# A change to a kernel

A Trainium2 kernel in raw Bass. Each change is traced through the code before it is run; then its result is given, and at the end why.

## The inputs

The reference program's inputs, by name, type and shape:

~~~text
x: float32 [1250, 1024]
src: int32 [20000]
dst: int32 [20000]
L0_gnn_ln_in_g: float32 [1024]
L0_gnn_ln_in_b: float32 [1024]
L0_gnn_W1: float32 [1024, 512]
L0_gnn_b1: float32 [512]
L0_gnn_W2: float32 [512, 256]
L0_gnn_b2: float32 [256]
L0_gnn_layer_Wa: float32 [3, 256, 256]
L0_gnn_layer_ba: float32 [3, 256]
L0_gnn_layer_Wb: float32 [3, 256, 256]
L0_gnn_layer_bb: float32 [3, 256]
L0_gnn_layer_ng: float32 [3, 256]
L0_gnn_layer_nb: float32 [3, 256]
L0_gnn_Wd1: float32 [256, 512]
L0_gnn_bd1: float32 [512]
L0_gnn_Wd2: float32 [512, 1024]
L0_gnn_bd2: float32 [1024]
L0_gnn_out_g: float32 [1024]
L0_gnn_out_b: float32 [1024]
L1_gnn_W_self0: float32 [1024, 1024]
L1_gnn_W_neigh0: float32 [1024, 1024]
L1_gnn_b0: float32 [1024]
L1_gnn_W_self1: float32 [1024, 1024]
L1_gnn_W_neigh1: float32 [1024, 1024]
L1_gnn_b1: float32 [1024]
~~~

## The kernel

This version passes the check below. Parts that the changes do not touch are left out, as marked.

~~~python
import concourse.bass as bass
from concourse import mybir
ALU = mybir.AluOpType
ACT = mybir.ActivationFunctionType
AX = mybir.AxisListType
F32 = mybir.dt.float32
F32R = mybir.dt.float32r
BF16 = mybir.dt.bfloat16
F16 = mybir.dt.float16
I32 = mybir.dt.int32
N, E = 1250, 20000
D, H, B, LAYERS = 1024, 512, 256, 3
NT = 125
T = N // NT
EC = 125
C = E // EC
PAIRS = T // 2
KD, KH, KB = D // 128, H // 128, B // 128
CH = 418
# ... lines 20 to 24 left out
EP = 80
DW = 50
WINDOWS = N // DW
KEYS = DW * T
# ... lines 29 to 32 left out
def raw(ap):
    return ap.bitcast(F32)
class Map:
    def __init__(self, nc, start):
        self.nc, self.at = nc, start
    def __call__(self, name, shape, dt):
        size = 2 if dt in (BF16, F16) else 4
        for n in shape[1:]:
            size *= n
        t = self.nc.alloc_sbuf_tensor_at(name, list(shape), dt, offset=self.at)
        self.at += -(-size // 32) * 32
        return t
def newton_rstd(dve, done, count, rstd, var_eps, root, scratch):
    dve.reciprocal(rstd, root).then_inc(done, 1)
    dve.wait_ge(done, count + 1)
    dve.tensor_tensor(scratch, rstd, rstd, ALU.mult).then_inc(done, 1)
    dve.wait_ge(done, count + 2)
    dve.tensor_tensor(scratch, scratch, var_eps, ALU.mult).then_inc(done, 1)
    dve.wait_ge(done, count + 3)
    dve.tensor_scalar(scratch, scratch, -0.5, 1.5, ALU.mult, ALU.add).then_inc(done, 1)
    dve.wait_ge(done, count + 4)
    dve.tensor_tensor(rstd, rstd, scratch, ALU.mult).then_inc(done, 1)
    dve.wait_ge(done, count + 5)
def carry_waits(eng, carried):
    eng.sem_inc(carried, 1)
def norm_stats(dve, step, count, stats, mean_var, var_eps, var_ready, halves, carried):
    for h, half in enumerate(halves):
        dve.bn_stats(stats[:, h, :], half).then_inc(step, 1)
    dve.wait_ge(step, count + len(halves))
    carry_waits(dve, carried)
    dve.bn_aggr(mean_var, stats).then_inc(step, 1)
    dve.wait_ge(step, count + len(halves) + 1)
    dve.tensor_scalar(var_eps, mean_var[:, 1:2], EPS, None, ALU.add).then_inc(var_ready, 1)
def norm_shift(dve, shift, mean_var, rstd, norm_ready):
    dve.scalar_tensor_tensor(out=shift, in0=mean_var[:, 0:1], scalar=-1.0, in1=rstd,
                             op0=ALU.mult, op1=ALU.mult).then_inc(norm_ready, 1)
def exact_counts(pe, max_degree, products):
    with pe.If(max_degree < EXACT_COUNTS):
        products(lambda ap: ap)
# ... lines 72 to 78 stand in the diff
    w_in, w_hi, w_ready = [sem("gw_in0"), sem("gw_in1")], sem("gw_hi"), sem("gw_ready")
    ones_set, dst_cast, edge_step, keys_ready = sem("ones_set"), sem("dst_cast"), sem("edge_step"), sem("keys_ready")
# ... lines 81 to 90 left out
        sem("norm_step"), sem("norm_ready"))
    xhat_ready, xhat_read, xt_affine, xt_hi, xt_split = (sem("xhat_ready"), sem("xhat_read"), sem("xt_affine"),
# ... lines 93 to 114 stand in the diff
    x_rows = [at(f"x_rows{u}", [128, D], F32) for u in range(2)]
    xhat = [at(f"xhat{u}", [128, D], F32) for u in range(2)]
# ... lines 117 to 122 left out
    ones = at("ones", [128, 128], F32)
    stats = at("stats", [128, 2, 2, 6], F32)
# ... lines 125 to 130 stand in the diff
    dst_i, src_i = at("dst_i", [128, 2, EC], I32), at("src_i", [128, 2, EC], I32)
    dst_f, src_f, part = at("dst_f", [128, 2, EC], F32), at("src_f", [128, 2, EC], F32), at("edge_part", [128, 2, EC], F32)
# ... lines 133 to 138 left out
    row = at("range_row", [128, 3 * PAIRS + WINDOWS], F32)
    trips = at("trips", [128, PAIRS], F32)
    pick = at("pick", [128, 2, VW], F32)
    assert at.at <= s.wide_at + 8 * NW * KH
# ... lines 143 to 148 stand in the diff
    def _(sp):
        sp.dma_start(dst_i[0:EP, :, :].rearrange("p j e -> p (j e)"), io["dst_chunks"]).then_inc(dst_in, 16)
        sp.dma_start(s.ident[:, :], io["ident"]).then_inc(table_in, 16)
# ... lines 152 to 154 left out
        sp.dma_start(iota[:, :], io["iota"]).then_inc(visit_in, 16)
        sp.dma_start(offsets[:, :, :, :].rearrange("p q g v -> p (q g v)"), io["key_offsets"].to_broadcast([128, 2 * VW]))\
          .then_inc(visit_in, 16)
        for to, name in ((s.ln_gb[:, :, :], "ln_gb"), (s.biases[:, :], "biases")):
            sp.dma_start(to, io[name]).then_inc(consts_in, 16)
# ... lines 160 to 191 stand in the diff
            if t > 0:
                act.wait_ge(xt_split, t)
            for k in range(KD):
# ... lines 195 to 203 stand in the diff
            act.activation(hi, w_f32[n][:, :], ACT.Copy).then_inc(w_hi, 1)
        def read_counts(p):
            with act.Fori(0, 2) as i:
                for j in range(GROUP):
                    g = GROUP * p + j
                    act.wait_ge(hot_free, GROUP * (STATIC * (p + 1) - 1) + j + 1)
                    act.activation(raw(s.at_[:, bass.ds(i * HT, HT), g * DW:(g + 1) * DW]),
                                   ps_counts[j][:, 0:KEYS].rearrange("p (d k) -> p k d", k=T)[:, bass.ds(i * HT, HT), :],
                                   ACT.Copy).then_inc(counts_out, 1)
        def relu(p, m):
# ... lines 214 to 243 stand in the diff
            pool.wait_ge(at_stored[p % 2], 32 * (p // 2 + 1))
            with pool.Fori(2 * p, 2 * p + 2) as t:
                block_t = raw(s.at_[0:NT, bass.ds(t, 1), bass.ds(t * NT, NT)]).rearrange("p a n -> p (a n)")
# ... lines 247 to 252 stand in the diff
        pool.tensor_scalar(part[0:EP, :, :], src_f[0:EP, :, :], 1.0 / NT, 0.5 / NT - 0.5, ALU.mult, ALU.add)\
            .then_inc(edge_step, 1)
        pool.wait_ge(edge_step, 2)
        pool.tensor_scalar(part[0:EP, :, :], part[0:EP, :, :], float(3 * 2 ** 22), None, ALU.add).then_inc(edge_step, 1)
        pool.wait_ge(edge_step, 3)
        pool.tensor_scalar(part[0:EP, :, :], part[0:EP, :, :], float(-3 * 2 ** 22), None, ALU.add).then_inc(edge_step, 1)
# ... lines 259 to 262 left out
        pool.tensor_tensor(keys[0][0:EP, :, :], keys[0][0:EP, :, :], part[0:EP, :, :], ALU.add).then_inc(keys_ready, 1)
        pool.tensor_scalar(part[0:EP, :, :], part[0:EP, :, :], float(-NT), None, ALU.mult).then_inc(edge_step, 1)
        pool.wait_ge(edge_step, 6)
        pool.tensor_tensor(keys[1][0:EP, :, :], src_f[0:EP, :, :], part[0:EP, :, :], ALU.add).then_inc(keys_ready, 1)
        pool.wait_ge(trips_ready, 1)
        pool.tensor_scalar(trips[0:1, 0:1], row[0:1, 0:1], 1.0, None, ALU.add).then_inc(trips_known, 1)
        for p in range(1, PAIRS):
            pool.wait_ge(trips_known, p)
            pool.tensor_tensor(trips[0:1, p:p + 1], trips[0:1, p - 1:p], row[0:1, p:p + 1], ALU.add).then_inc(trips_known, 1)
        pool.wait_ge(trips_known, PAIRS)
        pool.tensor_copy(trips_i[0:1, :], trips[0:1, :]).then_inc(trips_known, 1)
        pool.memset(raw(s.at_[:, :, N:NW]), 0.0).then_inc(padded, 1)
        for p in range(PAIRS):
            add_eye(p)
        pool.wait_ge(z1_split, 1)
        for hl in range(2):
            pool.memset(raw(s.wide[:, hl, :, N:NW]), 0.0).then_inc(padded, 1)
        pool.wait_ge(padded, 3)
    @block.vector
    def _(dve):
        def statistics(p):
            for u in range(2):
                dve.wait_ge(x_in[u], 16 * (p + 1))
                for h in range(2):
                    dve.bn_stats(stats[0:NT, u, h, :], x_rows[u][0:NT, 512 * h:512 * h + 512]).then_inc(stat_step, 1)
            dve.wait_ge(stat_step, 6 * p + 4)
            for u in range(2):
                dve.bn_aggr(mean_var[0:NT, u, :], stats[0:NT, u, :, :]).then_inc(stat_step, 1)
            dve.wait_ge(stat_step, 6 * p + 6)
            dve.tensor_scalar(var_eps[0:NT, :], mean_var[0:NT, :, 1], EPS, None, ALU.add).then_inc(var_ready, 1)
        def normalizer(p):
            dve.wait_ge(var_ready, p + 1)
            dve.wait_ge(root_ready, p + 1)
            newton_rstd(dve, norm_step, 5 * p, rstd[0:NT, :], var_eps[0:NT, :], root[0:NT, :], scratch[0:NT, :])
            dve.scalar_tensor_tensor(out=shift[0:NT, :], in0=mean_var[0:NT, :, 0], scalar=-1.0, in1=rstd[0:NT, :],
                                     op0=ALU.mult, op1=ALU.mult).then_inc(norm_ready, 1)
        def visit(n, g, v):
            slot = n % RING
            if n >= RING:
                dve.wait_ge(hot_free, n - RING + 1)
            dve.tensor_scalar(hot_src[0:EC, slot, 0:NT], iota[0:EC, 0:NT], tab[0:EC, 1, g, v:v + 1], None, ALU.is_equal)
            dve.tensor_scalar(hot_keys[0:EC, slot, :], iota[0:EC, :], tab[0:EC, 0, g, v:v + 1], None, ALU.is_equal)\
               .then_inc(hot_ready, 1)
        def more(p, first_trip, last_trip):
            own = window_visits(p)
            with dve.Fori(first_trip, last_trip) as trip:
                dve.tensor_scalar(visits[0:EP, own], visits[0:EP, own], 1.0, None, ALU.add).then_inc(more_visit, 1)
                dve.wait_ge(more_visit, trip)
                dve.tensor_scalar(more_pick[0:EP, 0, :], visits[0:EP, own], chunk_ids[0:EP, 0:1], None, ALU.is_equal)
                dve.tensor_scalar(more_pick[0:EP, 1, :], visits[0:EP, own], chunk_ids[0:EP, 1:2], None, ALU.is_equal)\
# ... lines 313 to 315 left out
                for j in range(GROUP):
                    g = GROUP * p + j
                    dve.tensor_scalar(more_src[0:EC, j, 0:NT], iota[0:EC, 0:NT], tab[0:EC, 1, g, STATIC:VISITS], None,
                                      ALU.is_equal)
                    mask = dve.tensor_scalar(more_keys[0:EC, j, :], iota[0:EC, :], tab[0:EC, 0, g, STATIC:VISITS], None,
# ... lines 321 to 324 left out
                dve.tensor_tensor(tab[0:EC, :, own, STATIC],
                                  ps_z1[0][0:EC, 0:2 * GROUP].rearrange("p (q g) -> p q g", q=2),
                                  offsets[0:EC, :, own, STATIC], ALU.subtract).then_inc(more_tab, 1)
# ... lines 328 to 339 stand in the diff
            dve.wait_ge(w_hi, n + 1)
            dve.tensor_tensor(lo, w_f32[n][:, :], raw(hi), ALU.subtract).then_inc(w_ready, 1)
# ... lines 342 to 345 left out
        dve.tensor_reduce(edge_max[0:EP, 0, :], dst_f[0:EP, :, :], AX.X, ALU.max).then_inc(rng_step, 1)
        dve.tensor_reduce(edge_max[0:EP, 1, :], dst_f[0:EP, :, :], AX.X, ALU.min).then_inc(rng_step, 1)
        dve.wait_ge(table_in, 32)
        dve.wait_ge(rng_step, 2)
        for q in range(2):
            for j in range(2):
                dve.tensor_scalar(diag[0:EP, q, j, :], s.ident[0:EP, 0:EP], edge_max[0:EP, q, j:j + 1], None, ALU.mult)\
# ... lines 353 to 361 left out
        dve.tensor_reduce(reach[0:WINDOWS, :], weighted[0:WINDOWS, :, :], AX.X, ALU.max).then_inc(rng_step, 1)
        dve.wait_ge(rng_step, 5)
        first, count = cols[0:WINDOWS, 0:1], cols[0:WINDOWS, 1:2]
        last = reach[0:WINDOWS, 0:1]
        dve.tensor_scalar(last, last, 1.0, None, ALU.max).then_inc(rng_step, 1)
        dve.tensor_scalar(first, reach[0:WINDOWS, 1:2], -1.0, float(C), ALU.mult, ALU.add).then_inc(rng_step, 1)
        dve.wait_ge(rng_step, 7)
        dve.scalar_tensor_tensor(out=first, in0=last, scalar=-1.0, in1=first, op0=ALU.add, op1=ALU.min).then_inc(rng_cols, 1)
        dve.wait_ge(rng_cols, 1)
        dve.tensor_tensor(count, last, first, ALU.subtract).then_inc(rng_cols, 1)
# ... lines 372 to 378 left out
        dve.tensor_scalar(need, most, float(-STATIC), 1.0, ALU.add, ALU.max).then_inc(trips_ready, 1)
        dve.wait_ge(trips_ready, 1)
        dve.tensor_scalar(limit, need, -1.0, float(C - STATIC), ALU.mult, ALU.add).then_inc(row_step, 1)
        dve.wait_ge(row_step, 2)
        dve.tensor_tensor(start.rearrange("p (q j) -> p q j", j=GROUP),
                          rows[0:1, 0:WINDOWS].rearrange("p (q j) -> p q j", j=GROUP),
                          limit.unsqueeze(2).broadcast_to([1, PAIRS, GROUP]), ALU.min).then_inc(row_step, 1)
        dve.wait_ge(row_step, 3)
        dve.wait_ge(visit_in, 48)
        dve.tensor_tensor(visit_ids[0:1, :, :], visit_ids[0:1, :, :],
                          start.unsqueeze(2).broadcast_to([1, WINDOWS, VISITS]), ALU.add).then_inc(visit_row, 1)
# ... lines 390 to 395 left out
        statistics(0)
        normalizer(0)
        dve.wait_ge(picks, 1)
        dve.tensor_tensor(tab[0:EC, :, :, :].rearrange("p q g v -> p (q g v)"), ps_counts[3][0:EC, 0:2 * VW],
# ... lines 400 to 417 stand in the diff
            more(p, first_trip, last_trip)
            first_trip = last_trip
# ... lines 420 to 440 stand in the diff
            t = 2 * p + u
# ... lines 442 to 449 stand in the diff
            mm.then_inc(xhat_read, 1)
        def count(n, j, start, stop):
            slot = n % RING
            pe.wait_ge(hot_ready, n + 1)
            mm = pe.matmul(ps_counts[j][:, 0:KEYS], hot_src[0:EC, slot, :], hot_keys[0:EC, slot, :],
                           start=start, stop=stop)
            mm.then_inc(hot_free, 1)
        def choose(out, width, chosen):
            for q in range(2):
                for j in range(2):
                    mm = pe.matmul(out[0:EC, q * width:(q + 1) * width], keys[q][0:EP, j, :], chosen(j),
                                   start=(j == 0), stop=(j == 1))
            return mm
        def more(p, first_trip, last_trip):
            with pe.Fori(first_trip, last_trip) as trip:
                pe.wait_ge(more_picked, trip)
                if p > 0:
                    pe.wait_ge(z1_relu, KH * p)
                choose(ps_z1[0][:, 0:2 * GROUP], GROUP, lambda j: more_pick[0:EP, j, :]).then_inc(more_picks, 1)
                pe.wait_ge(more_ready, trip)
                for j in range(GROUP):
                    mm = pe.matmul(ps_counts[j][:, 0:KEYS], more_src[0:EC, j, :], more_keys[0:EC, j, :],
                                   start=False, stop=False)
                mm.then_inc(more_free, 1)
        def dense(p):
# ... lines 475 to 488 stand in the diff
        pe.wait_ge(ones_set, 1)
        pe.wait_ge(rng_diag, 4)
# ... lines 491 to 494 left out
        for q in range(2):
            mm = pe.matmul(ps_counts[1][0:1, q * WINDOWS:(q + 1) * WINDOWS], cols[0:WINDOWS, q:q + 1],
                           s.ident[0:WINDOWS, 0:WINDOWS], start=True, stop=True)
        mm.then_inc(rng_rows, 1)
        pe.wait_ge(visit_row, 1)
        pe.matmul(ps_counts[2][0:EP, 0:VW], ones[0:1, 0:EP], visit_ids[0:1, :, :].rearrange("p g v -> p (g v)"),
                  start=True, stop=True).then_inc(visit_spread, 1)
        pe.wait_ge(keys_ready, 2)
# ... lines 503 to 518 stand in the diff
            more(p, first_trip, last_trip)
            first_trip = last_trip
# ... lines 521 to 536 stand in the diff
        sem("b_norm"))
    b_stats, b_var = sem("b_stats"), sem("b_var")
    t_mm, t_out, h_added, h_hi, h_ready = sem("t_mm"), sem("t_out"), sem("h_added"), sem("h_hi"), sem("h_ready")
    at = Map(nc, s.stage_at)
    w_f32 = at("w_f32", [128, 1024], F32)
    act_out = [at(f"act_out{u}", [128, CH], F32) for u in range(2)]
    bb_row = at("bb_row", [128, LAYERS, B], F32)
    b_mv = at("b_mv", [128, T, 2], F32)
    b_ve, b_rt, b_rs, b_scr = [at(f"b_{n}", [128, T], F32) for n in ("ve", "rt", "rs", "scr")]
# ... lines 546 to 551 stand in the diff
    ht = at("ht", [128, 2, KB, NW], F32R)
    zt = at("zt", [128, 2, KB, NW], F32R)
# ... lines 554 to 556 left out
    assert at.at <= s.ring_at, at.at - s.ring_at
    ps_z, ps_g, ps_t = s.banks[0:2], s.banks[2:6], s.banks[6:8]
    B2, BA, NG, NB, BD = KH, KH + KB, KH + KB + KB * LAYERS, KH + KB + 2 * KB * LAYERS, KH + KB + 3 * KB * LAYERS
    UNIT_W2, UNIT_WA, UNIT_B0, UNIT_WD1, UNIT_B1 = range(5)
    UNITS = UNIT_B1 + LAYERS - 1
# ... lines 562 to 565 left out
    GROUPS = list(zip(TILES, TILES[1:]))
    ROOTS = len(GROUPS)
    assert GROUPS == [(0, 3), (3, 6), (6, 10)]
    Z0 = ZC
    ZD = Z0 + ZC * LAYERS
    def chunk(j):
        return j % KB, slice((j // KB) * CH, (j // KB + 1) * CH)
    def over_layers(eng, layer):
        with eng.Fori(0, LAYERS - 1) as i:
            layer(i, False)
        layer(LAYERS - 1, True)
    def nodes(t):
        return slice(t * NT, (t + 1) * NT)
    def h_low(eng, i, t):
        eng.wait_ge(h_hi, T * i + t + 1)
        eng.tensor_tensor(ht[:, 1, :, nodes(t)], h_f32[:, :, nodes(t)], raw(ht[:, 0, :, nodes(t)]),
# ... lines 582 to 587 stand in the diff
            if n >= 2:
                sp.wait_ge(w_ready, n)
# ... lines 590 to 603 left out
    def _(pool):
        def halves(n, slot):
# ... lines 606 to 609 left out
            pool.tensor_tensor(s.wring[:, slot, 1, :], w_f32[:, :], raw(s.wring[:, slot, 0, :]), ALU.subtract)\
                .then_inc(w_ready, 1)
        def layer(i, last):
            def add(t):
# ... lines 614 to 637 left out
        for k in range(KH):
            hi, lo = [s.w_self[:, h, k * D:(k + 1) * D] for h in range(2)]
# ... lines 640 to 642 left out
    def _(act):
        def relu(n, j, bias):
            act.wait_ge(z_mm, n + 1)
            act.wait_ge(z_split, n + 1)
            carry_waits(act, s.carried)
            act.activation(act_out[j % 2][:, :], ps_z[j % 2][:, 0:CH], ACT.Relu,
                           bias=s.biases[:, bass.ds(bias, 1)]).then_inc(z_out, 1)
# ... lines 650 to 655 left out
        def turned(i, t):
# ... lines 657 to 659 left out
            for k in range(KB):
                act.activation(z_new[t % 2][:, k, :], ps_t[t % 2][:, k * NT:(k + 1) * NT], ACT.Relu,
                               bias=s.biases[:, bass.ds(NB + KB * i + k, 1)],
                               scale=s.biases[:, bass.ds(NG + KB * i + k, 1)]).then_inc(t_out, 1)
        def roots(i, group):
            lo, hi = GROUPS[group]
            act.wait_ge(b_var, ROOTS * i + group + 1)
            act.activation(b_rt[0:NT, lo:hi], b_ve[0:NT, lo:hi], ACT.Sqrt).then_inc(b_root, 1)
        def wd2_high(k):
            hi = s.w_self[:, 0, k * D:(k + 1) * D]
# ... lines 670 to 711 left out
        for j in range(ZC):
            act.wait_ge(z_mm, j + 1)
            k, cols = chunk(j)
            act.activation(h_f32[:, k, cols], ps_z[j % 2][:, 0:CH], ACT.Identity,
                           bias=s.biases[:, B2 + k:B2 + k + 1]).then_inc(z_out, 1)
# ... lines 717 to 724 left out
    def _(dve):
# ... lines 726 to 741 left out
        def variances(i, group):
            lo, hi = GROUPS[group]
# ... lines 744 to 749 left out
        def normalize(i, group):
            lo, hi = GROUPS[group]
            dve.wait_ge(b_var, ROOTS * i + group + 1)
            dve.wait_ge(b_root, ROOTS * i + group + 1)
            newton_rstd(dve, b_step, (T + 5 * ROOTS) * i + hi + 5 * group, b_rs[0:NT, lo:hi], b_ve[0:NT, lo:hi],
                        b_rt[0:NT, lo:hi], b_scr[0:NT, lo:hi])
            for t in range(lo, hi):
                dve.tensor_scalar(zb[0:NT, t, :], zb[0:NT, t, :], b_mv[0:NT, t, 0:1], b_rs[0:NT, t:t + 1],
                                  ALU.subtract, ALU.mult).then_inc(b_norm, 1)
        def layer(i, last):
# ... lines 760 to 776 left out
            normalize(i, 1)
# ... lines 778 to 785 left out
            normalize(i, 2)
            for t in range(2, 6):
                g(t)
            if last:
                for j in range(KH):
# ... lines 791 to 796 left out
                g(t)
        def split_wide(j):
# ... lines 799 to 814 stand in the diff
    @block.tensor
    def _(pe):
        def dense(out, w, x, k_tiles):
            for k in range(k_tiles):
                for p, (a, b) in enumerate(HALVES):
                    mm = pe.matmul(out, w(a, k), x(b, k), start=(k == 0 and p == 0),
                                   stop=(k == k_tiles - 1 and p == 2))
            return mm
# ... lines 823 to 826 left out
        def next_g(i, lo, hi):
            for t in range(lo, hi):
# ... lines 829 to 834 left out
        def with_counts(i, j):
            m, cols = chunk(j)
            pe.wait_ge(z_split, Z0 + ZC * i + j + 1)
            def products(cast):
                for k in range(T):
                    if j == 0:
                        pe.wait_ge(g_lo, T * i + k + 1)
                    for h in range(2):
                        mm = pe.matmul(ps_z[j % 2][:, 0:CH], cast(gn[0:NT, h, k, m * 128:(m + 1) * 128]),
                                       cast(s.at_[0:NT, k, cols]), start=(k == 0 and h == 0),
                                       stop=(k == T - 1 and h == 1))
                mm.then_inc(z_mm, 1)
            exact_counts(pe, max_degree, products)
        def second(i, c):
# ... lines 849 to 851 left out
            for t in range(TILES[c], TILES[c + 1]):
                if t >= 2:
                    pe.wait_ge(b_added, T * i + t - 1)
                mm = dense(ps_g[2 + t % 2][0:NT, 0:B], lambda h, k: zt[:, h, k, nodes(t)],
                           weights(SLOT[UNIT_B0], 0), KB)
                mm.then_inc(b_mm, 1)
        def turn(i, lo, hi):
            for t in range(lo, hi):
# ... lines 860 to 862 left out
                for k in range(KB):
                    mm = pe.transpose(ps_t[t % 2][:, k * NT:(k + 1) * NT], zb[0:NT, t, k * 128:(k + 1) * 128],
                                      s.ident[0:NT, 0:NT])
                mm.then_inc(t_mm, 1)
        def last_dense(c):
            wd1 = s.wring[:, SLOT[UNIT_WD1], :, :].rearrange("p h (k m) -> p h k m", k=KB)
            cols = slice(c * CH, (c + 1) * CH)
            pe.wait_ge(h_ready, T * (LAYERS - 1) + min(T, -(-(c + 1) * CH // NT)))
            for m in range(KH):
                j = KH * c + m
                pe.wait_ge(z_split, ZD + j + 1)
                mm = dense(ps_z[j % 2][:, 0:CH], lambda h, k: wd1[:, h, k, m * 128:(m + 1) * 128],
                           lambda h, k: ht[:, h, k, cols], KB)
                mm.then_inc(z_mm, 1)
        def layer(i, last):
# ... lines 878 to 897 left out
            next_g(i, 2, 6)
            turn(i, 6, T)
# ... lines 900 to 907 stand in the diff
            m, cols = chunk(j)
            if j >= 2:
                pe.wait_ge(z_out, j - 1)
            mm = dense(ps_z[j % 2][:, 0:CH], lambda h, k: w2[:, h, k, m * 128:(m + 1) * 128],
                       lambda h, k: s.wide[:, h, k, cols], KH)
# ... lines 913 to 920 stand in the diff
            g_tile(t, weights(SLOT[UNIT_WA], 0))
        pe.wait_ge(g_mm, T)
        pe.sem_inc(w_free, 1)
        pe.wait_ge(degree_known, 1)
        max_degree = pe.value_load(s.max_degree[0:1, 0:1], min_val=0, max_val=E)
        over_layers(pe, layer)
def decoder_block(nc, block, sem, io, s):
    x_in, row_in = s.dx_in, s.row_in
# ... lines 929 to 936 left out
    at = Map(nc, s.dec_at)
# ... lines 938 to 942 left out
    minus_mean, square_sum, var_eps, root, rstd, scratch = [
        [[at(f"dec_{n}{j}{u}", [128, 1], F32) for u in range(2)] for j in range(2)]
        for n in ("minus_mean", "square_sum", "var_eps", "root", "rstd", "scratch")]
    shift = [at(f"dec_shift{u}", [128, 1], F32) for u in range(2)]
    assert at.at <= s.row_at, at.at - s.row_at
    at = Map(nc, s.row_at + 5 * 4 * D)
# ... lines 949 to 954 left out
    def _(sp):
# ... lines 956 to 958 left out
        sp.dma_start(xo[2][:, :], io["x"][2 * NT:2 * NT + 128, :]).then_inc(x_in[2], 16)
        for t in range(3, T):
            sp.wait_ge(z2_ready, t - 2)
            sp.dma_start(xo[t % 3][:, :], io["x"][t * NT:t * NT + 128, :]).then_inc(x_in[t % 3], 16)
# ... lines 963 to 970 left out
    def _(pool):
# ... lines 972 to 977 left out
        for t in range(T):
# ... lines 979 to 986 left out
            if t < KD:
                pool.wait_ge(wn_in[u], 16 * (t // 2) + 16)
                hi, lo = [s.w_neigh[:, h, t * 512:(t + 1) * 512] for h in range(2)]
# ... lines 990 to 996 left out
    def _(act):
        def deviations(t, j):
            u = t % 2
            act.wait_ge(mean_ready[j], t + 1)
            act.activation(squares[0:NT, :], (z if j else y)[u][0:NT, :], ACT.Square,
                           bias=minus_mean[j][u][0:NT, :], accum_out=square_sum[j][u][0:NT, :]).then_inc(sq_ready[j], 1)
            act.wait_ge(sq_ready[j], t + 1)
            act.activation(root[j][u][0:NT, :], square_sum[j][u][0:NT, :], ACT.Sqrt, bias=eps[0:NT, :],
                           scale=1.0 / D).then_inc(root_ready[j], 1)
        def normalize(t):
            u = t % 2
            act.wait_ge(shift_ready, t + 1)
            act.wait_ge(x2_out[u], 16 * (t // 2) + 16)
            act.wait_ge(x2_turned, t + 1)
            act.activation(x2[u][0:NT, :], z[u][0:NT, :], ACT.Identity, bias=shift[u][0:NT, :],
                           scale=rstd[1][u][0:NT, :]).then_inc(x2_ready, 1)
# ... lines 1013 to 1087 left out
    def _(pe):
        def product(t):
            if t >= 2:
                pe.wait_ge(y_added, 2 * (t - 1))
            for c in range(2):
                for k in range(KH):
                    for p, (a, b) in enumerate(HALVES):
                        mm = pe.matmul(banks[2 * (t % 2) + c][0:NT, :], s.wide[:, a, k, t * NT:(t + 1) * NT],
# ... lines 1096 to 1098 left out
        def turn(t):
# ... lines 1100 to 1102 left out
            for k in range(KD):
                mm = pe.transpose(banks[4 + 2 * (t % 2) + k // 4][:, (k % 4) * NT:(k % 4 + 1) * NT],
# ... lines 1105 to 1112 left out
def turn_rows(pe, s, u):
    for k in range(KD):
        mm = pe.transpose(s.banks[4 + k // 4][:, (k % 4) * NT:(k % 4 + 1) * NT],
# ... lines 1116 to 1131 left out
    at = Map(nc, s.dec_at)
# ... lines 1133 to 1143 left out
    ps_g, ps_self, ps_t, ps_a = s.banks[0:2], s.banks[2:4], s.banks[4:6], s.banks[6:8]
# ... lines 1145 to 1151 left out
        for landed, count in s.x2_landed:
            sp.wait_ge(landed, count)
        def load_rows(i, u):
            sp.wait_ge(o_out[u], 16 * (HF + 2) + 16 * i)
            sp.dma_start(rows[u][:, :], io["h1_dram"][bass.ds(2 * i + u, 1), :, :].rearrange("a p d -> (a p) d"))\
              .then_inc(rows_in[u], 16)
# ... lines 1158 to 1371 left out
        max_degree = pe.value_load(s.max_degree[0:1, 0:1], min_val=0, max_val=E)
# ... lines 1373 to 1378 left out
def places(nc):
    s = Places()
    at = Map(nc, -(-nc.sbuf_base // 32) * 32)
    s.ident = at("ident", [128, 128], F32)
    s.deg_inv = at("deg_inv", [128, T], F32)
    s.deg = at("deg", [128, T], F32)
    s.max_degree = at("max_degree", [128, 1], I32)
# ... lines 1386 to 1388 left out
    s.wide = at("wide", [128, 2, KH, NW], F32R)
# ... lines 1390 to 1393 left out
    s.ring_at = at.at
# ... lines 1395 to 1397 left out
    at = Map(nc, s.g_at + 2 * T * 512 * 4)
# ... lines 1399 to 1404 left out
    at = Map(nc, s.row_at)
# ... lines 1406 to 1410 left out
    s.dx_in = [nc.alloc_semaphore(f"dx_in{u}") for u in range(3)]
    s.row_in = nc.alloc_semaphore("row_in")
# ... lines 1413 to 1416 left out
    s.banks = [nc.alloc_psum_tensor(f"bank{b}", [128, 512], F32) for b in range(8)]
# ... lines 1418 to 1471 left out
    io = {name: nc.dram_tensor(name, a.shape, mybir.dt.from_np(a.dtype), kind="ExternalInput").ap()
          for name, a in arrays.items()}
    for name, shape in (("at_dram", (T, 128, T, NT)), ("x2_dram", (T, 128, D)), ("h1_dram", (T, 128, D)),
                        ("y_dram", (T, 128, 512))):
        io[name] = nc.dram_tensor(name, shape, F32, kind="Internal").ap()
# ... lines 1477 to 1480 left out
~~~

## The check

Each version is built for the chip and then run in the instruction-level simulator with its race detector on. The run must end, and the outputs must be finite and agree with the reference within bounds. A version can fail by a data race, a semaphore race, a deadlock, NaN or inf, wrong values, a read of memory that it has not written, or a refusal by the build. The simulator fills memory that was never written with NaN and refuses most reads of bytes that still belong to an earlier tile.

## Change 1, to the kernel above

~~~diff
--- before.py
+++ after.py
@@ -72,7 +72,7 @@
     with pe.Else():
         products(raw)
 def graph_block(nc, block, sem, io, s):
-    RING, HT, PLACES = 12, T // 2, 128
+    RING, HT, NE = 12, T // 2, NT + 1
     dst_in, src_in, table_in, visit_in, consts_in = (sem("dst_in"), sem("src_in"), sem("table_in"),
         sem("visit_in"), sem("consts_in"))
     x_in = [sem("x_in0"), sem("x_in1")]
@@ -93,22 +93,18 @@
         sem("xt_hi"), sem("xt_split"))
     z1_mm, z1_relu, z1_hi, z1_split = sem("z1_mm"), sem("z1_relu"), sem("z1_hi"), sem("z1_split")
     at_stored, eye_added = [sem("at_stored0"), sem("at_stored1")], sem("eye_added")
-    deg_in, deg_summed, deg_mm, deg_known = sem("deg_in"), sem("deg_summed"), sem("deg_mm"), sem("deg_known")
     padded, places_set = sem("padded"), sem("places_set")
     at = Map(nc, s.work_at)
     w1 = at("w1", [128, 2, KD, H], F32R)
-    xt = at("xt", [128, 2, KD, 2 * NT], F32R)
+    xt = at("xt", [128, 3, 2, KD, NE], F32R)
     xt_f32 = at("xt_f32", [128, KD, NT], F32)
     hot_keys = at("hot_keys", [128, RING, KEYS], BF16)
     hot_src = at("hot_src", [128, RING, 128], BF16)
+    z1_f32 = at("z1_f32", [128, KH, 2 * NE], F32)
+    assert at.at <= s.ring_at, at.at - s.ring_at
+    at = Map(nc, s.ring_at + 8192)
     more_keys = at("more_keys", [128, GROUP, KEYS], BF16)
     more_src = at("more_src", [128, GROUP, 128], BF16)
-    z1_f32 = at("z1_f32", [128, KH, 2 * NT], F32)
-    iota = at("iota", [128, KEYS], F16)
-    assert at.at <= s.ring_at, at.at - s.ring_at
-    at = Map(nc, s.ring_at + 8192)
-    deg_parts = at("deg_parts", [128, T, NT], F32)
-    degrees = at("degrees", [128, NT], F32)
     offsets = at("offsets", [128, 2, WINDOWS, VISITS], F32)
     assert at.at <= s.stage_at
     at = Map(nc, s.stage_at)
@@ -125,6 +121,7 @@
     mean_var = at("mean_var", [128, 2, 2], F32)
     var_eps, root, rstd, shift, scratch = [at(n, [128, 2], F32) for n in ("var_eps", "root", "rstd", "shift", "scratch")]
     trips_i = at("trips_i", [128, PAIRS], I32)
+    iota = at("iota", [128, KEYS], F16)
     assert at.at <= nc.sbuf_usable_end, at.at - nc.sbuf_usable_end
     at = Map(nc, s.wide_at)
     w_f32 = [at(f"w_f32_{n}", [128, 1024], F32) for n in range(KD // 2 + 1)]
@@ -143,6 +140,10 @@
     ps_counts, ps_x, ps_z1 = s.banks[0:GROUP], s.banks[5:7], [s.banks[b] for b in (7, 5, 6, 7)]
     def node_cols(p, n=2):
         return slice(2 * p * NT, 2 * p * NT + n * NT)
+    def rows_slot(p, u):
+        return 1 if u else 2 * (p % 2)
+    def tile_halves(p):
+        return [(0, 2 * p), (1, 2 * p + 1)] if p % 2 == 0 else [(1, 2 * p), (0, 2 * p + 1)]
     def window_visits(p):
         return slice(p * GROUP, (p + 1) * GROUP)
     @block.sync
@@ -160,32 +161,34 @@
         for n in range(KD // 2 + 1):
             unit = io["W1_pairs"][n, :, :] if n < KD // 2 else io["w_units"][0, :, :]
             sp.dma_start(w_f32[n][:, :], unit).then_inc(w_in[min(n // 2, 1)], 16)
+        def load_rows(p):
+            for u in range(2):
+                sp.wait_ge(xhat_ready, 2 * p + u - 1)
+                t = 2 * p + u
+                sp.dma_start(x_rows[u][:, :], io["x"][t * NT:t * NT + 128, :]).then_inc(x_in[u], 16)
+        load_rows(1)
         for p in range(PAIRS):
-            if p + 1 < PAIRS:
-                for u in range(2):
-                    sp.wait_ge(xhat_ready, 2 * p + u + 1)
-                    t = 2 * p + 2 + u
-                    sp.dma_start(x_rows[u][:, :], io["x"][t * NT:t * NT + 128, :]).then_inc(x_in[u], 16)
+            if p + 2 < PAIRS:
+                load_rows(p + 2)
             sp.wait_ge(counts_out, 2 * GROUP * (p + 1))
             if p >= 2:
                 sp.wait_ge(eye_added, 2 * (p - 1))
             for t in (2 * p, 2 * p + 1):
                 sp.dma_start(io["at_dram"][t, :, :, :], raw(s.at_[:, :, t * NT:(t + 1) * NT])).then_inc(at_stored[p % 2], 16)
-        for u in range(2):
-            sp.wait_ge(at_stored[u], 32 * ((PAIRS + 1 - u) // 2))
-        sp.dma_start(deg_parts[0:T, :, :], io["at_dram"][:, NT, :, :]).then_inc(deg_in, 16)
+        s.at_landed = [(at_stored[u], 32 * ((PAIRS + 1 - u) // 2)) for u in range(2)]
     @block.scalar
     def _(act):
-        def normalize(p):
+        def take_root(p):
             act.wait_ge(var_ready, p + 1)
             act.activation(root[0:NT, :], var_eps[0:NT, :], ACT.Sqrt).then_inc(root_ready, 1)
+        def normalize(p, u):
+            t = 2 * p + u
             act.wait_ge(norm_ready, p + 1)
-            for u in range(2):
-                act.wait_ge(x_in[u], 16 * (p + 1))
-                if p > 0:
-                    act.wait_ge(xhat_read, 2 * (p - 1) + u + 1)
-                act.activation(xhat[u][0:NT, :], x_rows[u][0:NT, :], ACT.Identity, bias=shift[0:NT, u:u + 1],
-                               scale=rstd[0:NT, u:u + 1]).then_inc(xhat_ready, 1)
+            act.wait_ge(x_in[u], 16 * (p + 1))
+            if p > 0:
+                act.wait_ge(xhat_read, t - 1)
+            act.activation(xhat[u][0:NT, :], x_rows[u][0:NT, :], ACT.Identity, bias=shift[0:NT, u:u + 1],
+                           scale=rstd[0:NT, u:u + 1]).then_inc(xhat_ready, 1)
         def affine(p, u):
             t = 2 * p + u
             act.wait_ge(xhat_read, t + 1)
@@ -195,9 +198,9 @@
                 act.activation(xt_f32[:, k, :], ps_x[k // 4][:, (k % 4) * NT:(k % 4 + 1) * NT], ACT.Identity,
                                bias=s.ln_gb[:, 1, k:k + 1], scale=s.ln_gb[:, 0, k:k + 1]).then_inc(xt_affine, 1)
             act.wait_ge(xt_affine, KD * (t + 1))
-            if p > 0:
-                act.wait_ge(z1_mm, KH * p)
-            act.activation(xt[:, 0, :, u * NT:(u + 1) * NT], xt_f32[:, :, :], ACT.Copy).then_inc(xt_hi, 1)
+            if p + u > 1:
+                act.wait_ge(z1_mm, KH * (p + u - 1))
+            act.activation(xt[:, rows_slot(p, u), 0, :, 0:NT], xt_f32[:, :, :], ACT.Copy).then_inc(xt_hi, 1)
         def w1_high(n):
             hi = (w1[:, 0, 2 * n:2 * n + 2, :].rearrange("p k m -> p (k m)") if n < KD // 2 else s.wring[:, 0, 0, :])
             act.wait_ge(w_in[min(n // 2, 1)], 32 + 16 * min(n // 2, 1))
@@ -214,30 +217,44 @@
             act.wait_ge(z1_mm, KH * p + m + 1)
             if m == 0 and p > 0:
                 act.wait_ge(z1_split, p)
-            act.activation(z1_f32[:, m, :], ps_z1[m][:, 0:2 * NT], ACT.Relu,
+            act.activation(z1_f32[:, m, :], ps_z1[m][:, 0:2 * NE], ACT.Relu,
                            bias=s.biases[:, m:m + 1]).then_inc(z1_relu, 1)
         for u in range(2):
             act.dma_start(x_rows[u][:, :], io["x"][u * NT:u * NT + 128, :]).then_inc(x_in[u], 16)
-        normalize(0)
+        take_root(0)
+        normalize(0, 0)
+        normalize(0, 1)
         act.wait_ge(consts_in, 32)
+        affine(0, 0)
+        for n in range(KD // 2):
+            w1_high(n)
         for p in range(PAIRS):
-            affine(p, 0)
+            affine(p, 1)
             if p == 0:
-                for n in range(KD // 2):
-                    w1_high(n)
-            affine(p, 1)
-            read_counts(p)
+                take_root(1)
+                normalize(1, 0)
             if p + 1 < PAIRS:
-                normalize(p + 1)
-            for m in range(KH):
-                relu(p, m)
+                normalize(p + 1, 1)
             if p == 0:
                 w1_high(KD // 2)
+            if p + 1 < PAIRS:
+                affine(p + 1, 0)
+            if p + 2 < PAIRS:
+                take_root(p + 2)
+            read_counts(p)
+            relu(p, 0)
+            relu(p, 1)
+            if p + 2 < PAIRS:
+                normalize(p + 2, 0)
+            relu(p, 2)
+            relu(p, 3)
             act.wait_ge(z1_relu, KH * (p + 1))
             if p == 0:
                 act.wait_ge(w_ready, KD // 2 + 1)
                 act.wait_ge(tab_ready, 1)
-            act.activation(s.wide[:, 0, :, node_cols(p)], z1_f32[:, :, :], ACT.Copy).then_inc(z1_hi, 1)
+            for h, t in tile_halves(p):
+                hi = act.activation(s.wide[:, 0, :, t * NT:(t + 1) * NT], z1_f32[:, :, h * NE:h * NE + NT], ACT.Copy)
+            hi.then_inc(z1_hi, 1)
     @block.gpsimd
     def _(pool):
         def add_eye(p):
@@ -247,6 +264,7 @@
                 pool.tensor_tensor(block_t, block_t, s.ident[0:NT, 0:NT], ALU.add).then_inc(eye_added, 1)
         pool.memset(hot_src[:, :, :], 1.0).then_inc(places_set, 1)
         pool.memset(more_src[:, :, :], 1.0).then_inc(places_set, 1)
+        pool.memset(raw(xt[:, :, :, :, NT:NE]).rearrange("p s h k n -> p (s h k n)"), 0.0).then_inc(places_set, 1)
         pool.wait_ge(src_in, 16)
         pool.tensor_copy(src_f[0:EP, :, :], src_i[0:EP, :, :]).then_inc(edge_step, 1)
         pool.wait_ge(edge_step, 1)
@@ -328,12 +346,14 @@
         def norm_low(p, u):
             t = 2 * p + u
             dve.wait_ge(xt_hi, t + 1)
-            dve.tensor_tensor(xt[:, 1, :, u * NT:(u + 1) * NT], xt_f32[:, :, :],
-                              raw(xt[:, 0, :, u * NT:(u + 1) * NT]), ALU.subtract).then_inc(xt_split, 1)
+            hi, lo = [xt[:, rows_slot(p, u), h, :, 0:NT] for h in range(2)]
+            dve.tensor_tensor(lo, xt_f32[:, :, :], raw(hi), ALU.subtract).then_inc(xt_split, 1)
         def z1_low(p):
             dve.wait_ge(z1_hi, p + 1)
-            dve.tensor_tensor(s.wide[:, 1, :, node_cols(p)], z1_f32[:, :, :], raw(s.wide[:, 0, :, node_cols(p)]),
-                              ALU.subtract).then_inc(z1_split, 1)
+            for h, t in tile_halves(p):
+                hi, lo = [s.wide[:, hl, :, t * NT:(t + 1) * NT] for hl in range(2)]
+                low = dve.tensor_tensor(lo, z1_f32[:, :, h * NE:h * NE + NT], raw(hi), ALU.subtract)
+            low.then_inc(z1_split, 1)
         def w1_low(n):
             hi, lo = [w1[:, h, 2 * n:2 * n + 2, :].rearrange("p k m -> p (k m)") if n < KD // 2
                       else s.wring[:, 0, h, :] for h in range(2)]
@@ -400,18 +420,26 @@
                           offsets[0:EC, :, :, :].rearrange("p q g v -> p (q g v)"), ALU.subtract).then_inc(tab_ready, 1)
         dve.wait_ge(tab_ready, 1)
         dve.wait_ge(row_step, 5)
-        dve.wait_ge(places_set, 2)
+        dve.wait_ge(places_set, 3)
         n, first_trip = 0, 1
         for p in range(PAIRS):
             for j in range(GROUP):
                 for v in range(STATIC - 1):
                     visit(n, GROUP * p + j, v)
                     n += 1
-                if j in (1, 3):
-                    norm_low(p, j // 2)
-                if p == 0 and j in (2, 3):
-                    w1_low(2 * j - 4)
-                    w1_low(2 * j - 3)
+                if j == 3:
+                    norm_low(p, 1)
+                if p == 0:
+                    if j == 1:
+                        norm_low(0, 0)
+                        w1_low(0)
+                        w1_low(1)
+                    if j == 2:
+                        statistics(1)
+                        w1_low(2)
+                        w1_low(3)
+                    if j == 3:
+                        normalizer(1)
             if p == 0:
                 dve.wait_ge(trips_known, PAIRS + 1)
             last_trip = dve.value_load(trips_i[0:1, p:p + 1], min_val=p + 2, max_val=(C - STATIC) * (p + 1) + 1)
@@ -420,21 +448,17 @@
             for j in range(GROUP):
                 visit(n, GROUP * p + j, STATIC - 1)
                 n += 1
-            if p > 0:
+            if p + 2 < PAIRS:
+                statistics(p + 2)
+            if p == 0:
+                w1_low(KD // 2)
+            else:
                 z1_low(p - 1)
             if p + 1 < PAIRS:
-                statistics(p + 1)
-                normalizer(p + 1)
-            if p == 0:
-                w1_low(KD // 2)
-        dve.wait_ge(deg_in, 16)
-        dve.tensor_reduce(degrees[0:T, :], deg_parts[0:T, :, :].rearrange("p k n -> p n k"), AX.X, ALU.add)\
-           .then_inc(deg_summed, 1)
+                norm_low(p + 1, 0)
+            if p + 2 < PAIRS:
+                normalizer(p + 2)
         z1_low(PAIRS - 1)
-        dve.wait_ge(deg_mm, 1)
-        dve.tensor_scalar(s.deg[0:NT, :], ps_x[0][0:NT, 0:T], 1.0, None, ALU.max).then_inc(deg_known, 1)
-        dve.wait_ge(deg_known, 1)
-        dve.reciprocal(s.deg_inv[0:NT, :], s.deg[0:NT, :]).then_inc(deg_known, 1)
     @block.tensor
     def _(pe):
         def turn_norm(p, u):
@@ -442,8 +466,8 @@
             pe.wait_ge(xhat_ready, t + 1)
             if t > 0:
                 pe.wait_ge(xt_affine, KD * t)
-            if u == 0 and p > 0:
-                pe.wait_ge(z1_relu, KH * p - 1)
+            if p + u > 1:
+                pe.wait_ge(z1_relu, KH * (p + u - 1) - 1)
             for k in range(KD):
                 mm = pe.transpose(ps_x[k // 4][:, (k % 4) * NT:(k % 4 + 1) * NT],
                                   xhat[u][0:NT, k * 128:(k + 1) * 128], s.ident[0:NT, 0:NT])
@@ -475,14 +499,16 @@
             pe.wait_ge(xt_split, 2 * p + 2)
             if p == 0:
                 pe.wait_ge(w_ready, KD // 2)
-            pe.wait_ge(xt_affine, KD * (2 * p + 2))
+            own = slice(p % 2, p % 2 + 2)
             for m in range(KH):
                 if m == 3:
                     pe.wait_ge(z1_relu, KH * p + 1)
+                if m in (1, 2) and p + 1 < PAIRS:
+                    pe.wait_ge(xt_affine, KD * (2 * p + 2) + 4 * m)
                 for k in range(KD):
                     for q, (a, b) in enumerate(HALVES):
-                        mm = pe.matmul(ps_z1[m][:, 0:2 * NT], w1[:, a, k, m * 128:(m + 1) * 128],
-                                       xt[:, b, k, :], start=(k == 0 and q == 0), stop=(k == KD - 1 and q == 2))
+                        mm = pe.matmul(ps_z1[m][:, 0:2 * NE], w1[:, a, k, m * 128:(m + 1) * 128],
+                                       xt[:, own, b, k, :], start=(k == 0 and q == 0), stop=(k == KD - 1 and q == 2))
                 mm.then_inc(z1_mm, 1)
         pe.sem_inc(more_free, 1)
         pe.sem_inc(more_tab, 1)
@@ -503,16 +529,18 @@
         pe.wait_ge(picked, 2)
         choose(ps_counts[3], VW, lambda j: pick[0:EP, j, :]).then_inc(picks, 1)
         n, first_trip = 0, 1
+        turn_norm(0, 0)
         for p in range(PAIRS):
-            turn_norm(p, 0)
+            if p > 0:
+                turn_norm(p, 1)
             for j in range(GROUP):
                 if p > 0:
                     pe.wait_ge(counts_out, GROUP * (2 * p - 1) + j + 1)
                 for v in range(STATIC - 1):
                     count(n, j, v == 0, False)
                     n += 1
-                if j == 1:
-                    turn_norm(p, 1)
+                if p == 0 and j == 1:
+                    turn_norm(0, 1)
             if p == 0:
                 pe.wait_ge(trips_known, PAIRS + 1)
             last_trip = pe.value_load(trips_i[0:1, p:p + 1], min_val=p + 2, max_val=(C - STATIC) * (p + 1) + 1)
@@ -521,16 +549,16 @@
             for j in range(GROUP):
                 count(n, j, False, True)
                 n += 1
+            if p + 1 < PAIRS:
+                turn_norm(p + 1, 0)
             dense(p)
-        pe.wait_ge(deg_summed, 1)
-        pe.wait_ge(z1_relu, KH * PAIRS - 2)
-        pe.transpose(ps_x[0][0:NT, 0:T], degrees[0:T, :], s.ident[0:T, 0:T]).then_inc(deg_mm, 1)
 def encoder_block(nc, block, sem, io, s):
     w_in, w_hi, w_ready, w_free = sem("w_in"), sem("w_hi"), sem("w_ready"), sem("w_free")
     wd_in = [sem(f"wd_in{k}") for k in range(3)]
     wd_hi, wd_ready = sem("wd_hi"), sem("wd_ready")
     vec_in = sem("vec_in")
     degree_part, degree_row, degree_known = sem("degree_part"), sem("degree_row"), sem("degree_known")
+    deg_in, deg_summed, deg_turned, deg_step = sem("deg_in"), sem("deg_summed"), sem("deg_turned"), sem("deg_step")
     z_mm, z_out, z_hi, z_split = sem("z_mm"), sem("z_out"), sem("z_hi"), sem("z_split")
     g_mm, g_hi, g_lo = sem("g_mm"), sem("g_hi"), sem("g_lo")
     b_mm, b_added, b_step, b_root, b_norm = (sem("b_mm"), sem("b_added"), sem("b_step"), sem("b_root"),
@@ -546,6 +574,8 @@
     b_st = at("b_st", [128, T, 6], F32)
     z_new = [at(f"z_new{u}", [128, KB, NT], F32) for u in range(2)]
     degree_max = at("degree_max", [128, 1], F32)
+    deg_parts = nc.alloc_sbuf_tensor_at("deg_parts", [128, T, NT], F32, offset=at.at)
+    degrees = nc.alloc_sbuf_tensor_at("degrees", [128, NT], F32, offset=at.at + 4 * T * 128)
     zb = at("zb", [128, T, B], F32)
     assert at.at <= nc.sbuf_usable_end, at.at - nc.sbuf_usable_end
     at = Map(nc, s.work_at)
@@ -582,6 +612,9 @@
                           ALU.subtract).then_inc(h_ready, 1)
     @block.sync
     def _(sp):
+        for landed, count in s.at_landed:
+            sp.wait_ge(landed, count)
+        sp.dma_start(deg_parts[0:T, :, :], io["at_dram"][:, NT, :, :]).then_inc(deg_in, 16)
         for i in range(LAYERS):
             sp.dma_start(bb_row[:, i, :], io["bb"][i:i + 1, :].to_broadcast([128, B])).then_inc(vec_in, 16)
         for n in range(1, UNITS):
@@ -799,16 +832,24 @@
             k, c = j % KH, j // KH
             hi, lo = [s.wide[:, hl, k, c * CH:(c + 1) * CH] for hl in range(2)]
             split(ZD + j, hi, lo, act_out[j % 2][:, :])
-        dve.tensor_reduce(degree_max[0:NT, :], s.deg[0:NT, :], AX.X, ALU.max).then_inc(degree_part, 1)
         dve.sem_inc(z_split, 2)
-        dve.wait_ge(vec_in, 16 * LAYERS)
-        dve.wait_ge(degree_row, 1)
-        dve.tensor_reduce(s.max_degree[0:1, :], ps_t[0][0:1, 0:NT], AX.X, ALU.max).then_inc(degree_known, 1)
         for j in range(ZC):
             k, cols = chunk(j)
             split(j, ht[:, 0, k, cols], ht[:, 1, k, cols], h_f32[:, k, cols])
+        dve.wait_ge(deg_in, 16)
+        dve.tensor_reduce(degrees[0:T, :], deg_parts[0:T, :, :].rearrange("p k n -> p n k"), AX.X, ALU.add)\
+           .then_inc(deg_summed, 1)
+        dve.wait_ge(deg_turned, 1)
+        dve.tensor_scalar(s.deg[0:NT, :], ps_t[1][0:NT, 0:T], 1.0, None, ALU.max).then_inc(deg_step, 1)
+        dve.wait_ge(deg_step, 1)
+        dve.tensor_reduce(degree_max[0:NT, :], s.deg[0:NT, :], AX.X, ALU.max).then_inc(degree_part, 1)
+        dve.reciprocal(s.deg_inv[0:NT, :], s.deg[0:NT, :]).then_inc(deg_step, 1)
         for t in range(T):
+            if t == 4:
+                dve.wait_ge(degree_row, 1)
+                dve.tensor_reduce(s.max_degree[0:1, :], ps_t[0][0:1, 0:NT], AX.X, ALU.max).then_inc(degree_known, 1)
             g_low(0, t)
+        dve.wait_ge(vec_in, 16 * LAYERS)
         over_layers(dve, layer)
         for j in range(KH, KH * NCH):
             split_wide(j)
@@ -900,8 +941,6 @@
             next_g(i, 6, T)
             pe.wait_ge(g_mm, T * i + 2 * T)
             pe.sem_inc(w_free, 1)
-        pe.wait_ge(degree_part, 1)
-        pe.transpose(ps_t[0][0:1, 0:NT], degree_max[0:NT, :], s.ident[0:NT, 0:NT]).then_inc(degree_row, 1)
         w2 = s.wring[:, 0, :, :].rearrange("p h (k m) -> p h k m", k=KH)
         pe.wait_ge(w_ready, UNIT_W2 + 1)
         for j in range(ZC):
@@ -913,8 +952,13 @@
             mm.then_inc(z_mm, 1)
         pe.wait_ge(z_mm, ZC)
         pe.sem_inc(w_free, 1)
+        pe.wait_ge(deg_summed, 1)
+        pe.transpose(ps_t[1][0:NT, 0:T], degrees[0:T, :], s.ident[0:T, 0:T]).then_inc(deg_turned, 1)
         pe.wait_ge(w_ready, UNIT_WA + 1)
         for t in range(T):
+            if t == 4:
+                pe.wait_ge(degree_part, 1)
+                pe.transpose(ps_t[0][0:1, 0:NT], degree_max[0:NT, :], s.ident[0:NT, 0:NT]).then_inc(degree_row, 1)
             pe.wait_ge(z_split, 2 + KB * (((t + 1) * NT - 1) // CH + 1))
             if t >= 4:
                 pe.wait_ge(g_lo, t - 3)
~~~

### Trace

1. Hunks in order.
   - The graph block drops `PLACES` and adds `NE = NT + 1`.
   - The degree semaphores and buffers leave the graph block. `xt` becomes three slots of 126 columns, and `z1_f32` holds 2*NE columns. `more_keys` and `more_src` move to ring+8192, and `iota` moves to the stage area.
   - `rows_slot` and `tile_halves` are added.
   - SP loads x rows one pair earlier, and the `at_stored` waits become `s.at_landed`.
   - ACT splits `normalize` into `take_root` and `normalize(p, u)` and reorders its loop.
   - Pool zeroes the pad column of `xt` (`places_set` 3).
   - DVE and PE reorder norms, statistics and turns. `dense` gets finer waits.
   - The encoder loads and sums degrees itself, in bytes aliased with `zb`. It uses banks 6 and 7, and `deg_in`, `deg_summed`, `deg_turned`, `deg_step`.

2. Space. GROUP=5, KEYS=500, PAIRS=5. `xt` goes from 16000 to 3*2*8*126*4 = 24192 bytes, and `z1_f32` from 4000 to 4032. Leaving the work area are 5024+1280+1024 = 7328. Net growth there is 896 bytes. At ring+8192, 6304 replaces 5024+512, so 768 more. The stage area gains 1024. The bases are left out, so no total can be formed; the asserts guard all three.

3. Slots. p=0 uses slots 0,1 through `own = slice(0,2)`. p=1 has u=0 in slot 2 and u=1 in slot 1, `own` = slots 1,2, so half 0 is tile 3 and half 1 is tile 2. `tile_halves(1)` gives `[(1, 2), (0, 3)]`, which agrees. p=4 matches p=0. Each half of `z1_f32` starts at h*126 and 125 columns are taken, so the pad never reaches `s.wide`.

4. Is the pad written before PE reads it? Pool memsets `xt[..., NT:NE]` as its third `places_set`. DVE waits `places_set, 3` before any visit, and PE needs `hot_ready`. The 5-D view must be flattened, with 3,2,8,1 at steps 2016,1008,126,1. These merge to 48 elements at step 126 if the size-1 dimension is ignored; the builder's treatment of that is not printed. The moving operand [128,2,126] has 252 columns, equal to the output, 1008 bytes in one bank. The PSUM limit of 512 fp32 per matmul in the Trainium skill's PSUM page holds.

5. Overwrites of `xt`. affine(1,0) writes slot 2 for the first time, without a wait. affine(1,1) rewrites slot 1, read by dense(0), and waits `z1_mm` 4. affine(2,0) rewrites slot 0 and waits KH*1=4. affine(3,0) rewrites slot 2, read by dense(1), and waits 8. affine(4,1) waits 16, after dense(3). All match.

6. Banks 5 and 6. turn_norm(p+1,0) now precedes dense(p). Does dense overwrite unread transposes? dense(0) m=1 writes bank 5 after `xt_affine` 16+4, the four reads of bank 5. m=2 writes bank 6 after 24, the other four. For p=4 the waits vanish, but `xt_split` 10 follows tile 9's affines. Turns over dense output: turn_norm(1,1) waits `z1_relu` 3 (m=0..2 of pair 0), and turn_norm(2,0) also waits 3 and follows dense(0) only. turn_norm(2,1) waits 7. Correct.

7. dense(p) itself holds no wait for relu(p-1,3) ahead of m=0. `xt_split` 2p+2 follows `xt_hi` 2p+2 of affine(p,1), which ACT issues after `act.wait_ge(z1_relu, KH * p)` of the previous trip. That orders it.

8. Single statistics buffers. normalizer(1) overwrites `rstd` and `shift`. It waits `root_ready` 2, and take_root(1) comes after normalize(0,1). For p+2, take_root(p+2) comes after normalize(p+1,1). statistics(p+2) waits `x_in` of rows whose load waited for `xhat_ready` 2p+4, so `var_eps` is no longer needed by the preceding root. take_root(2) waits `var_ready` 3, behind normalizer(1)'s reads of `root`.

9. Row loads. load_rows(1) waits `xhat_ready` 1 and 2; load_rows(4) waits 7 and 8. Each is exactly the previous use of that buffer. xhat: normalize(1,0) waits `xhat_read` 1, (4,1) waits 8, which are the tiles two earlier. The increments on each `x_in` are serialised, so 16*(p+1) is unambiguous.

10. Deadlock, first trip. ACT does affine(0,0) and four w1_high. DVE at j=1 does norm_low(0,0), and PE turns tile 1 after j=1. ACT affine(0,1) needs `xt_split` 1, present. DVE at j=2 statistics(1) needs rows from SP, free after xhat 1,2. At j=3 norm_low(0,1) precedes normalizer(1), matching ACT's affine then take_root(1). normalize(1,0), (1,1), w1_high(4) follow. affine(1,0) needs PE's turn at the end of trip 0, which waits on nothing from read_counts(0). DVE statistics(2), w1_low(4), norm_low(1,0), normalizer(2) then meet ACT's take_root(2).

11. Middle trip, p=2. PE turn_norm(2,1) needs relu(1,2), placed after normalize(3,0). That needs `norm_ready` 4, set by DVE at the end of trip 1, and `xhat_read` 5, PE's turn(2,0) before dense(1). relu(2,0) needs `z1_split` 2, made by z1_low(1) in DVE's trip 2, before norm_low(3,0). PE's counts need read_counts(1), which waits on nothing later. Last trip, p=4: no new norms; z1_low(3), then z1_low(4) after `z1_hi` 5. No cycle.

12. `w_f32` lies in the wide area. The first write of `s.wide` still waits `w_ready` 5 and `tab_ready`. Two activations carry one increment on the second. Does an increment cover the earlier instruction? The Trainium skill's PSUM page calls the ScalarE and VectorE queues strict FIFO. `visit` already puts only the second write's increment before PE's reads of both.

13. Encoder degrees. SP waits 96 and 64 on `at_stored`, totals of three and two pairs, then loads row NT. `deg_parts` takes 5000 bytes and `degrees` ends at 5620 of `zb`'s 10240. The semaphores outlive the block in the way `s.x2_landed` is used. PE transposes [10,125] to [125,10] in bank 7 after `deg_summed`. DVE takes the maximum, waits `deg_step` 1, then reduces. `zb`'s writer is left out, but b_mm comes after PE's transpose.

14. Encoder order. PE at t=4 waits `degree_part` before its `g_lo` wait, and DVE sets it before g_low(0,0). DVE at t=4 waits `degree_row` after four g_low, whose g tiles 0..3 PE issued without it. Bank 7's read is finished before `degree_part`, and PE waits `degree_known` before the layers. `deg_step` 2 has no printed wait. The reciprocal precedes every `g_lo` increment in DVE's queue, so a reader in the layers is ordered through PE. A reader in the first g tiles would not be; those lines are left out. `vec_in` is still waited before the layers.

15. Weighing. No printed line yields a race or cycle. The remaining risks are the unseen space totals, the flattened memset and unseen readers of `s.deg`. The riskiest new access is dense(p) over banks 5 and 6 after the early turn, closed by `pe.wait_ge(xt_affine, KD * (2 * p + 2) + 4 * m)`. The forecast is a pass.

Verdict before the run: it passes the check (chance of passing: 77 in 100).

### Result

The version passed the check. It also gave the right result on a Trainium2 chip.

## Why change 1 passed

A near version deadlocked:

~~~text
DeadlockException: Deadlock detected!
simulate(): machine quiescent with 50 timeline(s) still parked — deadlock:
  core 0 I-1102: parked on SemWait { wait: SyncWait { sync_type: semaphore, id: 114, ant_name: Some("x_in0"), wait_mode: sem_ge_imm, wait_value: Some(48), wait_reg: None }, receive_overhead_ns: 7 }
  core 0 I-140: parked on SemWait { wait: SyncWait { sync_type: semaphore, id: 145, ant_name: Some("counts_out"), wait_mode: sem_ge_imm, wait_value: Some(10), wait_reg: None }, receive_overhead_ns: 0 }
[cut]
~~~

From that version to this one:

~~~diff
--- before.py
+++ after.py
@@ -162,10 +162,13 @@
             unit = io["W1_pairs"][n, :, :] if n < KD // 2 else io["w_units"][0, :, :]
             sp.dma_start(w_f32[n][:, :], unit).then_inc(w_in[min(n // 2, 1)], 16)
+        def load_rows(p):
+            for u in range(2):
+                sp.wait_ge(xhat_ready, 2 * p + u - 1)
+                t = 2 * p + u
+                sp.dma_start(x_rows[u][:, :], io["x"][t * NT:t * NT + 128, :]).then_inc(x_in[u], 16)
+        load_rows(1)
         for p in range(PAIRS):
-            if p + 1 < PAIRS:
-                for u in range(2):
-                    sp.wait_ge(xhat_ready, 2 * p + u + 1)
-                    t = 2 * p + 2 + u
-                    sp.dma_start(x_rows[u][:, :], io["x"][t * NT:t * NT + 128, :]).then_inc(x_in[u], 16)
+            if p + 2 < PAIRS:
+                load_rows(p + 2)
             sp.wait_ge(counts_out, 2 * GROUP * (p + 1))
             if p >= 2:
~~~

The easiest place to break is the rows of pair 2. DVE runs `statistics(p + 2)` at the end of trip 0, and its `dve.wait_ge(x_in[u], 16 * (p + 1))` then needs 48. ACT puts `take_root(p + 2)` before `read_counts(p)`, so it needs `var_ready` 3 from those statistics before it can produce any of the 10 `counts_out` increments of pair 0.

The near version loads pair 2 only in SP's second trip, behind the first trip's `sp.wait_ge(counts_out, 2 * GROUP * (p + 1))`, which is 10. The message shows `x_in0` parked at 48 and `counts_out` at 10. The first is likely DVE in `statistics(2)`, the second likely SP. The cycle is load, statistics, root, counts read, load.

The passing version calls `load_rows(1)` before the loop and `load_rows(p + 2)` before the `counts_out` wait. Pair 2 then needs only `xhat_ready` 3 and 4, from `normalize(1, 0)` and `normalize(1, 1)`, both ahead of `take_root(2)` on ACT. Later trips fit too: `load_rows(4)` stands behind `counts_out` 20, which `read_counts(1)` supplies before ACT reaches `take_root(4)`. The deciding rule comes from the code: SP meets its waits in program order. The two parked waits in the message fit the cycle.

The trace in hindsight. The forecast was right, but the trace closed the deciding risk only in part. Step 9 checked the `xhat_ready` thresholds, and step 10 placed `statistics(2)` against `take_root(2)`. Neither placed the pair 2 load against SP's wait for `counts_out` 10, the first order the near version gets wrong. Step 15 named banks 5 and 6 as riskiest instead.



The pass settles, for the build, the space totals that steps 2 and 15 left open and the flattened memset of step 4. Steps 13 and 14 rested on left-out lines for the later users of `zb` and `s.deg_inv`; the race detector reported nothing there.

To carry over. When statistics and root are moved one pair earlier, place the load that feeds them in its own queue, and check that no wait ahead of it needs an instruction that the consuming engine issues after that root.
